# A change to a kernel

A Trainium2 kernel in raw Bass. Each change is traced through the code before it is run; then its result is given, and at the end why.

## The inputs

From the reference program:

~~~python
kernel_name = 'mk_perceiver_d1_seqx_r4_7c4dc3'
~~~

The reference program's inputs, by name, type and shape:

~~~text
x: float32 [1, 128, 256]
ctx_1024: float32 [1, 12544, 256]
L0_xattn_Wq: float32 [256, 256]
L0_xattn_bq: float32 [256]
L0_xattn_Wk: float32 [256, 256]
L0_xattn_bk: float32 [256]
L0_xattn_Wv: float32 [256, 256]
L0_xattn_bv: float32 [256]
L0_attn_w_ln1: float32 [256]
L0_attn_w_ln2: float32 [256]
L0_attn_W_qkvz: float32 [256, 3072]
L0_attn_W_ba: float32 [256, 16]
L0_attn_conv_w: float32 [2048, 4]
L0_attn_dt_bias: float32 [8]
L0_attn_A_log: float32 [8]
L0_attn_gate_norm_w: float32 [128]
L0_attn_W_out: float32 [1024, 256]
L0_attn_W_router: float32 [256, 8]
L0_attn_W_gate_e: float32 [8, 256, 128]
L0_attn_W_up_e: float32 [8, 256, 128]
L0_attn_W_down_e: float32 [8, 128, 256]
L0_ffn_rw1: float32 [256, 1024]
L0_ffn_rb1: float32 [1024]
L0_ffn_rw2: float32 [1024, 8]
L0_ffn_rb2: float32 [8]
L0_ffn_W1: float32 [8, 256, 1024]
L0_ffn_b1: float32 [8, 1024]
L0_ffn_W2: float32 [8, 1024, 256]
L0_ffn_b2: float32 [8, 256]
~~~

## The kernel

This version passes the check below. Parts that the changes do not touch are left out, as marked.

~~~python
from contextlib import ExitStack
import concourse.bass as bass
from concourse import mybir
P = 128
T = 128
D = 256
DC = D // P
S = 12544
GT = 7
NG = S // P // GT
RING = 4
GK = GT * P
HALF = GK // 2
HK, HV = 4, 8
KEY, VAL = HK * P, HV * P
CONV = 2 * KEY + VAL
NCH = CONV // P
E = 8
FF = 1024
FC = FF // P
SLOTS = 4
LEVELS = 7
CHANNELS = (1, 0, 2, 3)
POOL_CHUNKS = 5
BLOCK_LEVEL = 5
V_LEVELS = (4, 5)
LN_EPS, RMS_EPS = 1e-5, 1e-6
NORM = 1.0 / 16.0
F32 = mybir.dt.float32
F32R = mybir.dt.float32r
U32 = mybir.dt.uint32
ALU = mybir.AluOpType
ACT = mybir.ActivationFunctionType
AX = mybir.AxisListType.X
def columns(sizes):
    at, out = 0, {}
    for name, n in sizes:
        out[name] = (at, at + n)
        at += n
    return out, at
EARLY, EARLY_N = columns([
# ... lines 42 to 47 left out
EARLY_CUTS = (0, EARLY["wq"][0], EARLY["wv"][0], EARLY_N)
LATE, LATE_USED = columns([
    ("qkvz", DC * (CONV + VAL)), ("ba", DC * 2 * HV), ("out", HV * D), ("gate", DC * E * P),
    ("up", DC * E * P), ("down", E * D), ("router", DC * E), ("rw1", DC * FF), ("rw2", FC * E)])
EXPERT_N = DC * FF + FC * D
LATE_PARTS = 10
FIRST_PARTS = 5
W_SLOTS = 2
PART_N = -(-LATE_USED // LATE_PARTS)
LATE_N = PART_N * LATE_PARTS
# ... lines 58 to 60 left out
def perceiver(nc, early, late, experts, ctx, ctx_T, bv, b2, out):
    with ExitStack() as stack:
        def sb(name, cols, dt=F32, rows=P):
            return stack.enter_context(nc.sbuf_tensor(name, [rows, cols], dt))
        def sem(name):
            return stack.enter_context(nc.semaphore(name))
        E_sb = sb("early_sb", EARLY_N)
        W_sb = sb("late_sb", LATE_N + W_SLOTS * EXPERT_N)
        with ExitStack() as overlay:
            w2_hi, h_hi = [overlay.enter_context(nc.sbuf_tensor(name, [P, cols], F32R)) for name, cols in
                           (("w2_hi", 2 * FC * D), ("h_hi", 2 * FF))]
        R1 = sb("ring", RING * GT * D)
        def parts(overlay, name, cols):
            return [overlay.enter_context(nc.sbuf_tensor(f"{name}_{part}", [P, cols], F32R)) for part in ("hi", "lo")]
# ... lines 75 to 77 left out
        with ExitStack() as overlay:
            PT = parts(overlay, "probsT", GK)
        with ExitStack() as overlay:
            w2_lo, h_lo = [overlay.enter_context(nc.sbuf_tensor(name, [P, cols], F32R)) for name, cols in
# ... lines 82 to 85 left out
        gateT = R2[0:E, 7168:7168 + P]
        b2_sb = sb("b2_sb", D, rows=E)
        psum = stack.enter_context(nc.psum_tensor("psum", [P, 8, 512], F32))
        bank = [psum[:, i, :] for i in range(8)]
        def early_at(name):
            a, b = EARLY[name]
            return E_sb[:, a:b]
        def late_at(name, **kw):
            a, b = LATE[name]
            return W_sb[:, a:b].rearrange("p (c n) -> p c n", **kw)
        x = early_at("x")
        ident = early_at("ident")
# ... lines 98 to 115 left out
        slots = [W_sb[:, LATE_N + j * EXPERT_N:LATE_N + (j + 1) * EXPERT_N] for j in range(W_SLOTS)]
# ... lines 117 to 119 left out
        G = R2[:, 4096:4096 + D]
# ... lines 121 to 123 left out
        AW = R1[:, 0:2048].rearrange("p (h a t) -> p h a t", h=HV, a=2)
        DT = R1[:, 2048:3072].rearrange("p (h t) -> p h t", h=HV)
        gstrict = R1[:, 3072:4096].rearrange("p (h t) -> p h t", h=HV)
        X = R1[:, 4096:5120].rearrange("p (h t) -> p h t", h=HV)
        Y = R1[:, 5120:6144].rearrange("p (h t) -> p h t", h=HV)
# ... lines 129 to 134 left out
        core = R2[:, 7168:8192].rearrange("p (h t) -> p h t", h=HV)
# ... lines 136 to 142 left out
        h32 = R1[:, 6144:7168].rearrange("p (c t) -> p c t", c=FC)
        hT = [part[:, :].rearrange("p (z c t) -> p z c t", z=2, c=FC) for part in (h_hi, h_lo)]
        w2 = [part[:, :].rearrange("p (z c n) -> p z c n", z=2, c=FC) for part in (w2_hi, w2_lo)]
        warm = sb("warm", P)
        xn = sb("xn", D)
        xT = sb("xT", D)
        QT = R2[:, 6784:7040]
        OT = R2[:, 7040:7296]
        scratch = R2[:, 7680:7936]
        hh = sb("hh", D)
        O = sb("O", D)
# ... lines 154 to 156 left out
        smalls, SMALL_N = columns([
            ("stats", 6), ("mv", 2), ("sd", 2), ("rs", 2), ("qb", 1), ("M", RING), ("mx", 1), ("nb", 2), ("dm", 2),
            ("al", 2), ("rowsum", 2), ("l", 1), ("rl", 1), ("w1p", DC), ("w2p", DC), ("negA", HV), ("beta", HV),
            ("u", HV), ("au", HV), ("sp", HV), ("g", HV), ("ba", 2 * HV), ("n2", 2 * HK), ("kap", HV), ("ki", HK), ("kn", HK), ("eq", HK),
            ("ms", HV), ("f", HV), ("lg", E), ("top", 8), ("w", 2), ("th", 1), ("idf", 8), ("e1", E), ("e2", E),
            ("route", E), ("gate", E), ("eps", 4), ("marks", 8), ("spare", 2)])
        sm = sb("smalls", SMALL_N)
        topi = sb("topi", 8, U32)
        def s_(name, a=0, b=None):
            lo, hi = smalls[name]
            return sm[:, lo + a:(hi if b is None else lo + b)]
        names = """early_in tables_in rows_in late_in out_done
            consts_set warm_set eps_set
            late2_in wqk_in dve_chain act_chain pool_chain conv_v steps_zeroed y_free mx_done l_done out_ready y_ident
            ln_var ln_sd ln_xn ln_T ln_xT q_ready q_done g_ready g_done bv_ready
            ctx_hi ctx_lo probsT_hi scores_ready max_ready exp_done alpha_done probs_transposed probsT_lo pv_done acc_done
            o_T o_copied att_ready
            var1_done sd1_done xz_done xz_T xz_copied_dve xz_copied_act x2_copied_act ba_done ba_read u_ready ln1p_done rates_done gs_done
            proj_bank tap0_done conv_done silu_done z_done zs_done
            beta_done sq_done n2_done n2_read kn_in decay_done exp_decay dt_done gram_done aw_done vT_done bv_done
            y_init x_T x_init t_mm t_done ty_mm y_done delta_mm delta_done o_mm osq_done ms_done f_sd f_done core_dve core_act zo_done raw_v core_T coreT_done
            out_mm h_done hsd_done x2_done x2_T x2_copied_dve lg_mm th_in th_done gu_mm gact_done prod_done prod_T prodT_done
            moe_mm x3_done ln3_sd xf_done xf_T xf_copied r1_mm rel_dve rel_act sc_mm sc_in sc_th gate_done gate_T gateT_done b2_mm
            h_mm w2_hi_done w2_lo_pool w2_lo_dve h_act h_dve h_hi_done h_lo_done y_mm h0_done""".split()
        s = {n: sem(n) for n in names}
        ctx_in = [sem(f"ctx_in{r}") for r in range(RING)]
        ctxT_in = [sem(f"ctxT_in{r}") for r in range(RING)]
        x_done = [sem(f"x_done{r}") for r in range(2)]
        slot_in = [sem(f"slot_in{r}") for r in range(SLOTS)]
        def half(t, c):
            return t[:, c * P:(c + 1) * P]
        def block_pairs(bs):
            return [(slice(r, r + bs), slice(r + bs, r + 2 * bs)) for r in range(0, P, 2 * bs)]
        def slot_full(i, j):
            return i * 16 + 16
        def slot_w2(j):
            return slots[j][:, DC * FF:EXPERT_N].rearrange("p (c n) -> p c n", c=FC)
        block = stack.enter_context(nc.Block())
        @block.sync
        def _(sp):
            def early_part(i, done):
                at = slice(EARLY_CUTS[i], EARLY_CUTS[i + 1])
                sp.dma_start(E_sb[:, at], early[:, at]).then_inc(s[done], 16)
            early_part(0, "early_in")
            early_part(1, "wqk_in")
            sp.dma_start(bv_sb[:, :], bv).then_inc(s["rows_in"], 16)
            sp.dma_start(b2_sb[:, :], b2).then_inc(s["rows_in"], 16)
            ctx_g = ctx.rearrange("(p g t) d -> p g (t d)", p=P, g=NG)
            R1g = R1[:, :].rearrange("p (r n) -> p r n", r=RING)
            def group(g, r):
                sp.dma_start(R1g[:, r, :], ctx_g[:, g, :]).then_inc(ctx_in[r], 16)
            def part(i, done):
                sp.dma_start(W_sb[:, bass.ts(i, PART_N)], late[i, :, :]).then_inc(s[done], 16)
            def group_T(g, r):
                sp.dma_start(ringT[:, r].rearrange("p c k -> p (c k)"), ctx_T[g, :, :]).then_inc(ctxT_in[r], 16)
            def next_T(g, r):
                sp.wait_ge(s["scores_ready"], g + 1)
                group_T(g + RING, r)
            def next_N(g, r):
                sp.wait_ge(s["ctx_lo"], g + 1)
                group(g + RING, r)
            group_T(0, 0)
            group(0, 0)
            early_part(2, "tables_in")
            for r in range(1, RING):
                group_T(r, r)
                group(r, r)
            next_T(0, 0)
            for i in range(NG - RING):
                if i + 1 < NG - RING:
                    next_T(i + 1, (i + 1) % RING)
                next_N(i, i % RING)
                if i % 2 == 0:
                    part(i // 2, "late_in")
            for i in range(FIRST_PARTS, LATE_PARTS):
                part(i, "late2_in")
            sp.wait_ge(s["scores_ready"], NG)
            for j in range(SLOTS):
                if j == W_SLOTS:
                    sp.wait_ge(s["pv_done"], NG)
                sp.dma_start(slots[j], experts[j, :, :]).then_inc(slot_in[j], 16)
            for j in range(SLOTS):
                sp.wait_ge(s["y_mm"], j + 3)
                sp.dma_start(slots[j], experts[SLOTS + j, :, :]).then_inc(slot_in[j], 16)
            sp.wait_ge(s["out_ready"], 1)
            sp.dma_start(out, O[:, :]).then_inc(s["out_done"], 16)
            sp.wait_ge(s["out_done"], 16)
        @block.gpsimd
        def _(pool):
            nc.gpsimd.memset(warm[:, :], 1.0).then_inc(s["warm_set"], 1)
            nc.gpsimd.memset(s_("eps", 0, 1), LN_EPS).then_inc(s["eps_set"], 1)
            nc.gpsimd.memset(s_("eps", 1, 2), LN_EPS * RMS_EPS).then_inc(s["eps_set"], 1)
            nc.gpsimd.memset(s_("eps", 2, 3), RMS_EPS).then_inc(s["eps_set"], 1)
            nc.gpsimd.memset(s_("eps", 3, 4), 1.0).then_inc(s["eps_set"], 1)
            nc.gpsimd.memset(sixteenth[:, :], NORM).then_inc(s["consts_set"], 1)
            nc.gpsimd.memset(O[:, :], 0.0).then_inc(s["consts_set"], 1)
            nc.gpsimd.memset(s_("l"), 0.0).then_inc(s["consts_set"], 1)
            nc.gpsimd.memset(s_("M", 0, 1), -3e38).then_inc(s["consts_set"], 1)
            def ctx_lo_parts(g, r):
                pool.wait_ge(s["ctx_hi"], g + 1)
                nc.gpsimd.tensor_tensor(ctxNv[1][:, r % 2], ring[:, r], ctxNv[0][:, r % 2], ALU.subtract).then_inc(s["ctx_lo"], 1)
            with pool.Fori(0, 3) as i:
                for j in range(RING):
                    ctx_lo_parts(i * RING + j, j)
            for g in range(3 * RING, NG):
                ctx_lo_parts(g, g % RING)
            pool.wait_ge(s["pv_done"], NG)
            pool.wait_ge(s["early_in"], 16)
            nc.gpsimd.tensor_copy(Y, ident.rearrange("p (a t) -> p a t", a=1).to_broadcast([P, HV, P])).then_inc(s["y_ident"], 1)
            for i in range(2):
                nc.gpsimd.memset(steps[i], 0.0).then_inc(s["steps_zeroed"], 1)
            pool.wait_ge(s["tables_in"], 16)
            pool.wait_ge(s["rates_done"], 1)
            nc.gpsimd.tensor_tensor(gstrict, strict.rearrange("p (a t) -> p a t", a=1).to_broadcast([P, HV, T]),
                                    s_("g").rearrange("p (h t) -> p h t", t=1).to_broadcast([P, HV, T]), ALU.mult).then_inc(s["gs_done"], 1)
            for b in range(2):
                pool.wait_ge(s["exp_decay"], b + 1)
                d = DT[:, 4 * b:4 * b + 4, :]
                nc.gpsimd.tensor_tensor(d, d, tri.rearrange("p (a t) -> p a t", a=1).to_broadcast([P, 4, T]), ALU.mult).then_inc(s["dt_done"], 1)
            for b in range(2):
                pool.wait_ge(s["raw_v"], b + 1)
                chunks = slice(2 * HK + 4 * b, 2 * HK + 4 * b + 4)
                for d in range(4):
                    w = conv_w[:, chunks, 3 - d:4 - d].to_broadcast([P, 4, T - d])
                    product = qkvT[:, chunks, :] if d == 0 else tap[:, 4 * b:4 * b + 4, d:T]
                    nc.gpsimd.tensor_tensor(product, rawv[:, 4 * b:4 * b + 4, 0:T - d], w, ALU.mult).then_inc(s["pool_chain"], 1)
                    pool.wait_ge(s["pool_chain"], 6 * b + max(1, 2 * d))
                    if d > 0:
                        nc.gpsimd.tensor_tensor(qkvT[:, chunks, d:T], qkvT[:, chunks, d:T], product, ALU.add)\
                            .then_inc(s["conv_v" if d == 3 else "pool_chain"], 1)
                        pool.wait_ge(s["conv_v"] if d == 3 else s["pool_chain"], b + 1 if d == 3 else 6 * b + 2 * d + 1)
            for lv in range(3, LEVELS):
                pool.wait_ge(s["ty_mm"], 2 * (lv - 2))
                nc.gpsimd.memset(steps[lv % 2], 0.0).then_inc(s["steps_zeroed"], 1)
            with pool.Fori(0, E // SLOTS) as i:
                for j in range(SLOTS):
                    e = i * SLOTS + j
                    pool.wait_ge(s["w2_hi_done"], e + 1)
                    at = slice(0, POOL_CHUNKS)
                    nc.gpsimd.tensor_tensor(w2[1][:, j % 2, at], slot_w2(j)[:, at], w2[0][:, j % 2, at], ALU.subtract).then_inc(s["w2_lo_pool"], 1)
        @block.tensor
        def _(pe):
            def keep_warm(n):
                for _ in range(n):
                    nc.tensor.matmul(bank[7][:, 0:P], warm[:, :], warm[:, :], start=True, stop=True)
            def transposes(pairs, done):
                for o, i in pairs:
                    last = nc.tensor.transpose(o, i, ident)
                last.then_inc(done, 1)
            def wide(o, lhs, rhs, n=DC):
                for c in range(n):
                    last = nc.tensor.matmul(o, lhs(c), rhs(c), start=(c == 0), stop=(c == n - 1))
                return last
# ... lines 310 to 316 left out
            pe.wait_ge(s["consts_set"], 4)
            nc.tensor.matmul(bank[3][:, 0:D], sixteenth[:, :], bv_sb[:, :], start=True, stop=True).then_inc(s["bv_ready"], 1)
            pe.wait_ge(s["ln_xT"], 1)
            for m in range(DC):
# ... lines 321 to 325 left out
            a = EARLY["bk"][0]
            wide(bank[6][:, D:D + 1], lambda c: half(QT, c), lambda c: E_sb[:, a + c:a + c + 1]).then_inc(s["g_ready"], 1)
            def scores(g, r, filled, first=False):
                if not first:
                    pe.wait_ge(s["exp_done"], g - 1)
                pe.wait_ge(ctxT_in[r], filled)
                for hf in range(2):
                    last = wide(bank[2 * (r % 2) + hf][:, 0:HALF], lambda c: G[:, c * P:(c + 1) * P],
                                lambda c: ringT[:, r, c, hf * HALF:(hf + 1) * HALF])
                last.then_inc(s["scores_ready"], 1)
            def probs_transposes(g, first=False):
                pe.wait_ge(s["exp_done"], g + 1)
                if not first:
                    pe.wait_ge(s["probsT_lo"], g * 2)
                for q, tiles in ((0, range(0, 4)), (1, range(4, 7))):
                    transposes([(bank[4 + q][:, (t % 4) * P:(t % 4 + 1) * P], probs[:, t * P:(t + 1) * P]) for t in tiles],
                               s["probs_transposed"])
            def attend(g, r):
                pe.wait_ge(s["acc_done"], g + 1)
                pe.wait_ge(s["ctx_lo"], g + 1)
                terms = [(t, a, b) for tiles in (range(4), range(4, GT)) for a, b in ((0, 0), (1, 0), (0, 1)) for t in tiles]
                for i, (t, a, b) in enumerate(terms):
                    if i == 0:
                        pe.wait_ge(s["probsT_lo"], g * 2 + 1)
                    if i == 4 * 3:
                        pe.wait_ge(s["probsT_lo"], g * 2 + 2)
                    last = nc.tensor.matmul(bank[6 + r % 2][:, 0:D], probsT[a][:, t, :], ctxNv[b][:, r % 2, t, :],
                                            start=(i == 0), stop=(i == len(terms) - 1))
                last.then_inc(s["pv_done"], 1)
# ... lines 355 to 380 left out
            def project(i):
                for k in range(4):
                    n = 4 * CHANNELS[i] + k
                    last = wide(bank[1 + i][:, k * P:(k + 1) * P], lambda c: w_qkvz[:, c, n * P:(n + 1) * P], lambda c: half(xT, c))
                last.then_inc(s["proj_bank"], 1)
            def project_z(b):
                wide(bank[5 + b][:, :], lambda c: half(xT, c),
                     lambda c: w_qkvz[:, c, CONV + 512 * b:CONV + 512 * (b + 1)]).then_inc(s["z_done"], 1)
# ... lines 389 to 401 left out
            def lengths(first):
                for c in range(first, first + HK):
                    last = nc.tensor.matmul(bank[0][:, c:c + 1], squares[:, c, :], ones[:, 0:1], start=True, stop=True)
                last.then_inc(s["n2_done"], 1)
            def gram(k, other):
                o = bank[1 + k // 2][:, (k % 2) * 256 + other * P:(k % 2) * 256 + (other + 1) * P]
                return nc.tensor.matmul(o, qkvT[:, HK + k, :], qkvT[:, HK + k if other == 0 else k, :], start=True, stop=True)
# ... lines 409 to 482 left out
            def core_transposes(b):
                pe.wait_ge(s["core_dve"], b + 1)
                pe.wait_ge(s["core_act"], b + 1)
                transposes([(bank[3 + b][:, k * P:(k + 1) * P], core[:, 4 * b + k, :]) for k in range(4)], s["core_T"])
            def project_out(heads):
                pe.wait_ge(s["coreT_done"], heads[0] // 4 + 1)
                for h in heads:
                    last = nc.tensor.matmul(bank[0][:, 0:D], coreT[:, h, :], w_out[:, h, :], start=(h == 0), stop=(h == HV - 1))
                return last
# ... lines 492 to 502 left out
            pe.wait_ge(s["late2_in"], 16 * (LATE_PARTS - FIRST_PARTS))
            wide(bank[1][:, D:D + E], lambda c: half(xT, c), lambda c: w_router[:, c, :]).then_inc(s["lg_mm"], 1)
            def gate_up(b, o, w):
                wide(bank[o + b][:, :], lambda c: half(xT, c), lambda c: w[:, c, 512 * b:512 * (b + 1)]).then_inc(s["gu_mm"], 1)
            def products(b):
                pe.wait_ge(s["prod_done"], 4 * b + 4)
                transposes([(bank[3 + b][:, k * P:(k + 1) * P], prod[:, 4 * b + k, :]) for k in range(4)], s["prod_T"])
            def downs(experts):
                pe.wait_ge(s["prodT_done"], experts[0] // 4 + 1)
                for e in experts:
                    last = nc.tensor.matmul(bank[0][:, 0:D], prodT[:, e, :], w_down[:, e, :], start=(e == 0), stop=(e == E - 1))
                return last
# ... lines 515 to 531 left out
                if n % 2:
                    last.then_inc(s["r1_mm"], 1)
            for n in range(FC):
                if n % 4 == 0:
                    pe.wait_ge(s["rel_dve"], n // 4 + 1)
                if n % 4 == 2:
                    pe.wait_ge(s["rel_act"], n // 4 + 1)
                last = nc.tensor.matmul(bank[0][:, D:D + E], relT[:, n, :], rw2[:, n, :], start=(n == 0), stop=(n == FC - 1))
            last.then_inc(s["sc_mm"], 1)
            def hidden(i, j):
                w1 = slots[j][:, 0:DC * FF].rearrange("p (c n) -> p c n", c=DC)
                pe.wait_ge(slot_in[j], slot_full(i, j))
                for b in range(2):
                    for k in range(4):
                        n = 4 * b + k
                        last = wide(bank[3 + 2 * (j % 2) + b][:, k * P:(k + 1) * P], lambda c: w1[:, c, n * P:(n + 1) * P], lambda c: half(xT, c))
                    last.then_inc(s["h_mm"], 1)
            def output(i, j):
                e = i * SLOTS + j
                pe.wait_ge(s["y_free"], e + 1)
                pe.wait_ge(s["w2_lo_pool"], e + 1)
                pe.wait_ge(s["w2_lo_dve"], e + 1)
                terms = [(n, a, b) for chunks in (range(4), range(4, FC)) for a, b in ((0, 0), (1, 0), (0, 1)) for n in chunks]
                for t, (n, a, b) in enumerate(terms):
                    if t % 12 == 0:
                        pe.wait_ge(s["h_lo_done"], e * 2 + (t // 12 + 3))
                    last = nc.tensor.matmul(bank[1 + j % 2][:, 0:D], hT[a][:, j % 2, n, :], w2[b][:, j % 2, n, :],
                                            start=(t == 0), stop=(t == len(terms) - 1))
                last.then_inc(s["y_mm"], 1)
            with pe.Fori(0, E // SLOTS) as i:
                hidden(i, 0)
                for j in range(SLOTS):
                    if j < SLOTS - 1:
                        hidden(i, j + 1)
                    output(i, j)
            pe.wait_ge(s["gate_done"], 1)
            nc.tensor.transpose(bank[7][0:E, 0:P], s_("gate"), ident).then_inc(s["gate_T"], 1)
            pe.wait_ge(s["gateT_done"], 1)
            nc.tensor.matmul(bank[0][:, 0:D], gateT[:, :], b2_sb[:, :], start=True, stop=True).then_inc(s["b2_mm"], 1)
        @block.scalar
        def _(act):
            chain = [0]
            def link(ins):
                chain[0] += 1
                ins.then_inc(s["act_chain"], 1)
                act.wait_ge(s["act_chain"], chain[0])
            act.wait_ge(s["eps_set"], 4)
            nc.scalar.activation(s_("spare", 0, 1), s_("eps", 3, 4), ACT.Sqrt).then_inc(s["act_chain"], 1)
            chain[0] += 1
            act.wait_ge(s["early_in"], 16)
            act.wait_ge(s["ln_var"], 1)
            nc.scalar.activation(s_("sd", 0, 1), s_("mv", 1, 2), ACT.Sqrt, bias=s_("eps", 0, 1)).then_inc(s["ln_sd"], 1)
            nc.scalar.activation(s_("negA"), early_at("A_log"), ACT.Exp)
            act.wait_ge(s["q_ready"], 1)
            a = EARLY["bq"][0]
            for m in range(DC):
                nc.scalar.activation(QT[:, m * P:(m + 1) * P], bank[5][:, m * P:(m + 1) * P], ACT.Identity,
                                     bias=E_sb[:, a + m:a + m + 1]).then_inc(s["q_done"], 1)
            def exps(g, r, first=False):
                act.wait_ge(s["max_ready"], g + 1)
                if not first:
                    act.wait_ge(s["probs_transposed"], g * 2)
                act.wait_ge(s["acc_done"], g + 1)
                b = r % 2
                nc.scalar.activation(probs[:, :].rearrange("p (z k) -> p z k", z=2), psum[:, 2 * b:2 * b + 2, 0:HALF], ACT.Exp,
                                     bias=s_("nb", b, b + 1), accum_out=s_("rowsum", b, b + 1)).then_inc(s["exp_done"], 1)
                nc.scalar.activation(s_("al", b, b + 1), s_("M", (r + 1) % RING, (r + 1) % RING + 1), ACT.Exp, scale=-1.0,
                                     bias=s_("M", r, r + 1)).then_inc(s["alpha_done"], 1)
            def ctx_hi_parts(g, r, filled, first=False):
                act.wait_ge(ctx_in[r], filled)
                if not first:
                    act.wait_ge(s["pv_done"], g - 1)
                nc.scalar.activation(ctxNv[0][:, r % 2], ring[:, r], ACT.Copy).then_inc(s["ctx_hi"], 1)
            def probs_hi_parts(g, first=False):
                if not first:
                    act.wait_ge(s["pv_done"], g)
                for q, tiles in ((0, 4), (1, 3)):
                    act.wait_ge(s["probs_transposed"], g * 2 + (q + 1))
                    nc.scalar.activation(probsT[0][:, 4 * q:4 * q + tiles, :], bank[4 + q][:, 0:tiles * P].rearrange("p (t q) -> p t q", q=T),
                                         ACT.Copy).then_inc(s["probsT_hi"], 1)
            ctx_hi_parts(0, 0, 16, first=True)
            ctx_hi_parts(1, 1, 16, first=True)
# ... lines 614 to 622 left out
            act.wait_ge(s["o_T"], 1)
            nc.scalar.activation(OT[:, :], bank[0][:, 0:D], ACT.Copy).then_inc(s["o_copied"], 1)
            act.wait_ge(s["var1_done"], 1)
            nc.scalar.activation(s_("sd", 1, 2), s_("mv", 1, 2), ACT.Sqrt, bias=s_("eps", 1, 2), scale=1.0 + RMS_EPS).then_inc(s["sd1_done"], 1)
            nc.scalar.activation(s_("sd", 0, 1), s_("mv", 1, 2), ACT.Sqrt, bias=s_("eps", 0, 1)).then_inc(s["sd1_done"], 1)
            act.wait_ge(s["xz_T"], 1)
            nc.scalar.activation(half(xT, 1), bank[6][:, 0:P], ACT.Copy, scale=s_("w1p", 1, 2)).then_inc(s["xz_copied_act"], 1)
            link(nc.scalar.activation(s_("spare", 1, 2), s_("eps", 3, 4), ACT.Exp))
            act.wait_ge(s["tables_in"], 16)
# ... lines 632 to 658 left out
            def silu_v(b):
                act.wait_ge(s["conv_v"], b + 1)
                at = slice(2 * HK + 4 * b, 2 * HK + 4 * b + 4)
                nc.scalar.activation(qkvT[:, at, :], qkvT[:, at, :], ACT.Silu).then_inc(s["silu_done"], 1)
            def copy_x(lv):
                act.wait_ge(s["x_T"], 2 * lv + 1)
                nc.scalar.activation(X[:, 0:4, :], bank[3][:, :].rearrange("p (h t) -> p h t", h=4), ACT.Copy).then_inc(x_done[0], 1)
# ... lines 666 to 682 left out
            for b in range(2):
                act.wait_ge(s["delta_mm"], b + 1)
                nc.scalar.activation(delta[:, 4 * b:4 * b + 4, :], bank[3 + b][:, :].rearrange("p (h t) -> p h t", h=4), ACT.Copy).then_inc(s["delta_done"], 1)
            act.wait_ge(s["o_mm"], 1)
            nc.scalar.activation(squares[:, 0:4, :], bank[5][:, :].rearrange("p (h t) -> p h t", h=4), ACT.Square).then_inc(s["osq_done"], 1)
# ... lines 688 to 704 left out
            act.wait_ge(s["x2_T"], 1)
            nc.scalar.activation(half(xT, 1), bank[2][:, 0:P], ACT.Copy, scale=s_("w2p", 1, 2)).then_inc(s["x2_copied_act"], 1)
            link(nc.scalar.activation(scratch[:, :], hh[:, :], ACT.Square, accum_out=s_("sd", 0, 1)))
            nc.scalar.activation(s_("sd", 1, 2), s_("sd", 0, 1), ACT.Sqrt, scale=1.0 / D, bias=s_("eps", 2, 3)).then_inc(s["hsd_done"], 1)
            act.wait_ge(s["th_in"], 1)
            nc.scalar.activation(s_("th"), s_("dm", 0, 1), ACT.Tanh, scale=0.5).then_inc(s["th_done"], 1)
# ... lines 711 to 715 left out
            for b in range(2):
                act.wait_ge(s["prod_T"], b + 1)
                nc.scalar.activation(prodT[:, 4 * b:4 * b + 4, :], bank[3 + b][:, :].rearrange("p (h t) -> p h t", h=4), ACT.Copy).then_inc(s["prodT_done"], 1)
            act.wait_ge(s["x3_done"], 1)
            nc.scalar.activation(s_("sd", 0, 1), s_("mv", 1, 2), ACT.Sqrt, bias=s_("eps", 0, 1)).then_inc(s["ln3_sd"], 1)
            a = EARLY["rb1"][0]
            for i in (1, 3):
                act.wait_ge(s["r1_mm"], i + 1)
                for n in (2 * i, 2 * i + 1):
                    last = nc.scalar.activation(relT[:, n, :], half(bank[3 + i], n % 2), ACT.Relu, bias=E_sb[:, a + n:a + n + 1])
                last.then_inc(s["rel_act"], 1)
            act.wait_ge(s["sc_in"], 1)
            nc.scalar.activation(s_("th"), s_("dm", 0, 1), ACT.Tanh, scale=0.5).then_inc(s["sc_th"], 1)
            a = EARLY["b1"][0]
            act.wait_ge(s["moe_mm"], 1)
            with act.Fori(0, E // SLOTS) as i:
                for j in range(SLOTS):
                    e = i * SLOTS + j
                    act.wait_ge(slot_in[j], slot_full(i, j))
                    act.wait_ge(s["y_mm"], e + 1)
                    nc.scalar.activation(w2[0][:, j % 2], slot_w2(j), ACT.Copy).then_inc(s["w2_hi_done"], 1)
                    act.wait_ge(s["h_mm"], e * 2 + 1)
                    act.wait_ge(s["h_lo_done"], e * 2 + 1)
                    for k in range(4):
                        last = nc.scalar.activation(h32[:, k, :], bank[3 + 2 * (j % 2)][:, k * P:(k + 1) * P], ACT.Relu,
                                                    bias=E_sb[:, bass.ds(i * (SLOTS * FC) + (a + j * FC + k), 1)])
                    last.then_inc(s["h_act"], 1)
                    act.wait_ge(s["h_act"], e + 1)
                    nc.scalar.activation(hT[0][:, j % 2, 0:4, :], h32[:, 0:4, :], ACT.Copy).then_inc(s["h_hi_done"], 1)
                    act.wait_ge(s["h_dve"], e + 1)
                    nc.scalar.activation(hT[0][:, j % 2, 4:8, :], h32[:, 4:8, :], ACT.Copy).then_inc(s["h_hi_done"], 1)
            act.wait_ge(s["gate_T"], 1)
            nc.scalar.activation(gateT[:, :], bank[7][0:E, 0:P], ACT.Copy).then_inc(s["gateT_done"], 1)
        @block.vector
        def _(dve):
            V = nc.vector
            chain = [0]
            def link(ins):
                chain[0] += 1
                ins.then_inc(s["dve_chain"], 1)
                dve.wait_ge(s["dve_chain"], chain[0])
            def moments(t):
                link(V.bn_stats(s_("stats"), t))
                return V.bn_aggr(s_("mv"), s_("stats"))
            V.memset(s_("marks", 0, 1), 0.0).then_inc(s["y_free"], 2)
            V.memset(s_("marks", 1, 2), 0.0).then_inc(s["y_mm"], 2)
            V.memset(s_("marks", 5, 6), 0.0).then_inc(s["h_lo_done"], 2)
            V.memset(s_("marks", 2, 3), 0.0).then_inc(s["acc_done"], 2)
            dve.wait_ge(s["early_in"], 16)
            moments(x).then_inc(s["ln_var"], 1)
            dve.wait_ge(s["ln_sd"], 1)
            link(V.reciprocal(s_("rs", 0, 1), s_("sd", 0, 1)))
            V.tensor_scalar(xn[:, :], x, s_("mv", 0, 1), s_("rs", 0, 1), ALU.subtract, ALU.mult).then_inc(s["ln_xn"], 1)
            V.tensor_scalar(s_("w1p"), early_at("w_ln1"), 1.0, None, ALU.add).then_inc(s["dve_chain"], 1)
            V.tensor_scalar(s_("w2p"), early_at("w_ln2"), 1.0, None, ALU.add).then_inc(s["dve_chain"], 1)
            chain[0] += 2
            dve.wait_ge(s["ln_T"], 1)
            V.tensor_copy(xT[:, :], bank[4][:, 0:D]).then_inc(s["ln_xT"], 1)
            dve.wait_ge(s["bv_ready"], 1)
            V.tensor_tensor(xb[:, :], bank[3][:, 0:D], x, ALU.add).then_inc(s["g_done"], 1)
            dve.wait_ge(s["g_ready"], 1)
            V.tensor_copy(s_("qb"), bank[6][:, D:D + 1]).then_inc(s["g_done"], 1)
# ... lines 778 to 780 left out
            def maxima(g, r):
                b = r % 2
                dve.wait_ge(s["scores_ready"], g + 1)
                V.tensor_reduce(s_("mx"), psum[:, 2 * b:2 * b + 2, 0:HALF], mybir.AxisListType.XY, ALU.max).then_inc(s["mx_done"], 1)
                dve.wait_ge(s["mx_done"], g * 2 + 1)
                new = s_("M", (r + 1) % RING, (r + 1) % RING + 1)
                V.tensor_scalar(new, s_("mx"), s_("qb"), s_("M", r, r + 1), ALU.add, ALU.max).then_inc(s["mx_done"], 1)
                dve.wait_ge(s["mx_done"], g * 2 + 2)
                V.tensor_scalar(s_("nb", b, b + 1), new, -1.0, s_("qb"), ALU.mult, ALU.add).then_inc(s["max_ready"], 1)
            def accumulate(g, b):
                dve.wait_ge(s["pv_done"], g + 1)
                dve.wait_ge(s["acc_done"], g + 2)
                V.scalar_tensor_tensor(O[:, :], O[:, :], s_("al", b, b + 1), bank[6 + b][:, 0:D], ALU.mult, ALU.add).then_inc(s["acc_done"], 1)
            def sums(g, b, first=False):
                dve.wait_ge(s["exp_done"], g + 1)
                dve.wait_ge(s["alpha_done"], g + 1)
                if not first:
                    dve.wait_ge(s["l_done"], g)
                V.tensor_scalar(s_("l"), s_("l"), s_("al", b, b + 1), s_("rowsum", b, b + 1), ALU.mult, ALU.add).then_inc(s["l_done"], 1)
            def probs_lo_parts(g):
                for q, tiles in ((0, 4), (1, 3)):
                    dve.wait_ge(s["probsT_hi"], g * 2 + (q + 1))
                    V.tensor_tensor(probsT[1][:, 4 * q:4 * q + tiles, :], bank[4 + q][:, 0:tiles * P].rearrange("p (t q) -> p t q", q=T),
                                    probsT[0][:, 4 * q:4 * q + tiles, :], ALU.subtract).then_inc(s["probsT_lo"], 1)
            maxima(0, 0)
            maxima(1, 1)
# ... lines 807 to 839 left out
            link(V.scalar_tensor_tensor(s_("sp"), s_("u"), 0.0, s_("au"), ALU.max, ALU.add))
            V.scalar_tensor_tensor(s_("g"), s_("sp"), -1.0, s_("negA"), ALU.mult, ALU.mult).then_inc(s["rates_done"], 1)
            def taps(i):
                dve.wait_ge(s["tap0_done"], i + 1)
                for d in (1, 2, 3):
                    for k in range(4):
                        n = 4 * CHANNELS[i] + k
                        last = V.scalar_tensor_tensor(qkvT[:, n, d:T], bank[1 + i][:, k * P:(k + 1) * P - d], conv_w[:, n, 3 - d:4 - d],
                                                      qkvT[:, n, d:T], ALU.mult, ALU.add)
                        last.then_inc(s["conv_done" if d == 3 and k == 3 else "dve_chain"], 1)
                    chain[0] += 4 if d < 3 else 3
                    dve.wait_ge(s["dve_chain"], chain[0])
# ... lines 852 to 887 left out
                def first(t, b, z):
                    return t[:, 4 * b:4 * b + 4, :].rearrange("p h (n z w) -> p h n z w", z=2, w=bs)[:, :, :, z, :]
                def four(t):
                    return t.rearrange("p (h n w) -> p h n w", h=4, w=bs)
# ... lines 892 to 916 left out
            for b in range(2):
# ... lines 918 to 935 left out
                chain[0] += 1
            dve.wait_ge(s["h0_done"], 1)
            dve.wait_ge(s["out_mm"], 1)
            V.tensor_tensor(hh[:, :], bank[0][:, 0:D], h0[:, :], ALU.add).then_inc(s["h_done"], 1)
            dve.wait_ge(s["h_done"], 1)
            dve.wait_ge(s["x2_T"], 1)
            V.tensor_scalar(half(xT, 0), bank[1][:, 0:P], s_("w2p", 0, 1), None, ALU.mult).then_inc(s["x2_copied_dve"], 1)
            dve.wait_ge(s["hsd_done"], 1)
            V.reciprocal(s_("rs", 0, 1), s_("sd", 1, 2)).then_inc(s["x2_done"], 1)
            dve.wait_ge(s["x2_done"], 1)
            link(V.tensor_tensor(xh[:, :], x1[:, :], hh[:, :], ALU.add))
            def gates(out, half_tanh, tanh_done, scale):
                link(V.max(s_("top"), s_("lg")))
                link(V.max_index(topi[:, :], s_("top"), s_("lg")))
                V.tensor_scalar(s_("dm", 0, 1), s_("top", 0, 1), s_("top", 1, 2), scale, ALU.subtract, ALU.mult).then_inc(s[half_tanh], 1)
                link(V.tensor_copy(s_("idf"), topi[:, :]))
                link(V.tensor_scalar(s_("e1"), early_at("iota"), s_("idf", 0, 1), None, ALU.is_equal))
                link(V.tensor_scalar(s_("e2"), early_at("iota"), s_("idf", 1, 2), None, ALU.is_equal))
                dve.wait_ge(s[tanh_done], 1)
                link(V.tensor_scalar(s_("w", 0, 1), s_("th"), 0.5, 0.5, ALU.mult, ALU.add))
                link(V.tensor_scalar(s_("w", 1, 2), s_("th"), -0.5, 0.5, ALU.mult, ALU.add))
                link(V.tensor_scalar(s_("e1"), s_("e1"), s_("w", 0, 1), None, ALU.mult))
                return V.scalar_tensor_tensor(out, s_("e2"), s_("w", 1, 2), s_("e1"), ALU.mult, ALU.add)
# ... lines 959 to 973 left out
            link(V.reciprocal(s_("rs", 0, 1), s_("sd", 0, 1)))
            V.tensor_scalar(xn[:, :], O[:, :], s_("mv", 0, 1), s_("rs", 0, 1), ALU.subtract, ALU.mult).then_inc(s["xf_done"], 1)
            dve.wait_ge(s["xf_T"], 1)
            V.tensor_copy(xT[:, :], bank[1][:, 0:D]).then_inc(s["xf_copied"], 1)
            a = EARLY["rb1"][0]
            for i in (0, 2):
                dve.wait_ge(s["r1_mm"], i + 1)
                for n in (2 * i, 2 * i + 1):
                    last = V.tensor_scalar(relT[:, n, :], half(bank[3 + i], n % 2), E_sb[:, a + n:a + n + 1], 0.0, ALU.add, ALU.max)
                last.then_inc(s["rel_dve"], 1)
            dve.wait_ge(s["sc_mm"], 1)
            link(V.tensor_tensor(s_("lg"), bank[0][:, D:D + E], early_at("rb2"), ALU.add))
            gates(s_("gate"), "sc_in", "sc_th", 1.0).then_inc(s["gate_done"], 1)
            dve.wait_ge(s["gate_done"], 1)
            a = EARLY["b1"][0]
            gcol = smalls["gate"][0]
            def add_output(i, j):
                e = i * SLOTS + j
                dve.wait_ge(s["y_mm"], e + 3)
                dve.wait_ge(s["y_free"], e + 2)
                V.scalar_tensor_tensor(O[:, :], bank[1 + j % 2][:, 0:D], sm[:, bass.ds(i * SLOTS + (gcol + j), 1)], O[:, :], ALU.mult, ALU.add)\
                    .then_inc(s["y_free"], 1)
            with dve.Fori(0, E // SLOTS) as i:
                for j in range(SLOTS):
                    e = i * SLOTS + j
                    at = slice(POOL_CHUNKS, FC)
                    dve.wait_ge(s["w2_hi_done"], e + 1)
                    V.tensor_tensor(w2[1][:, j % 2, at], slot_w2(j)[:, at], w2[0][:, j % 2, at], ALU.subtract).then_inc(s["w2_lo_dve"], 1)
                    dve.wait_ge(s["h_mm"], e * 2 + 2)
                    dve.wait_ge(s["h_lo_done"], e * 2 + 2)
                    for k in range(4, FC):
                        last = V.tensor_scalar(h32[:, k, :], bank[4 + 2 * (j % 2)][:, (k - 4) * P:(k - 3) * P],
                                               E_sb[:, bass.ds(i * (SLOTS * FC) + (a + j * FC + k), 1)], 0.0, ALU.add, ALU.max)
                    last.then_inc(s["h_dve"], 1)
                    for b in range(2):
                        at = slice(4 * b, 4 * b + 4)
                        dve.wait_ge(s["h_hi_done"], e * 2 + (b + 1))
                        V.tensor_tensor(hT[1][:, j % 2, at, :], h32[:, at, :], hT[0][:, j % 2, at, :], ALU.subtract).then_inc(s["h_lo_done"], 1)
                    if j > 0:
                        add_output(i, j - 1)
                add_output(i, SLOTS - 1)
            dve.wait_ge(s["y_free"], E + 2)
            dve.wait_ge(s["b2_mm"], 1)
            V.tensor_tensor(O[:, :], bank[0][:, 0:D], O[:, :], ALU.add).then_inc(s["out_ready"], 1)
def _chunks(w):
    k, n = w.shape
    return w.reshape(k // P, P, n).transpose(1, 0, 2).reshape(P, -1)
def _constants():
    import numpy as np
    s, t = np.arange(P)[:, None], np.arange(P)[None, :]
    out = {
        "ident": (s == t), "tri": (s <= t), "strict": (s > t),
        "m0": (s == 2 * np.arange(P // 2)[None, :]),
# ... lines 1027 to 1035 left out
def kernel(**inputs):
# ... lines 1037 to 1041 left out
    def rows(v):
        return np.broadcast_to(v[None, :], (P, v.shape[0]))
    def cols(v):
        return v.reshape(-1, P).T
# ... lines 1046 to 1056 left out
    def by_input(w):
        return w.transpose(1, 0, 2).reshape(w.shape[1], -1)
    w1, w2 = a["L0_ffn_W1"], a["L0_ffn_W2"]
    experts = np.stack([np.concatenate([_chunks(w1[k]), _chunks(w2[k])], axis=1) for k in range(E)])
# ... lines 1061 to 1075 left out
    args = [nc.dram_tensor(k, v.shape, mybir.dt.from_np(v.dtype), kind="ExternalInput").ap() for k, v in arrays.items()]
    args.append(nc.dram_tensor("out_0", (1, T, D), F32, kind="ExternalOutput").ap().rearrange("b t d -> (b t) d"))
# ... lines 1078 to 1081 left out
~~~

## The check

Each version is built for the chip and then run in the instruction-level simulator with its race detector on. The run must end, and the outputs must be finite and agree with the reference within bounds. A version can fail by a data race, a semaphore race, a deadlock, NaN or inf, wrong values, a read of memory that it has not written, or a refusal by the build. The simulator fills memory that was never written with NaN and refuses most reads of bytes that still belong to an earlier tile. The race detector takes semaphore waits and drains, with what follows from them, as order. Queue order serves between TensorE's matmuls and transposes, except in the row-tile case below; on another engine it does not order a compute instruction's write after an earlier compute instruction's read, whatever the distance. It also counts as data races, when nothing orders them, two engines on one PSUM bank and 32-partition quadrant, reads included; two matmuls from different row tiles of one tiling mode into one bank and quadrant; and two Pool instructions in which different Q7 cores both read or both write the same 16 partitions, the cores being counted from each operand's start partition. A wait on an engine's compute instruction covers its earlier compute instructions. Most reads of SBUF or PSUM bytes last written under another tensor's name are refused, padding included.

## Change 1, to the kernel above

~~~diff
--- before.py
+++ after.py
@@ -24,6 +24,7 @@
 POOL_CHUNKS = 5
 BLOCK_LEVEL = 5
 V_LEVELS = (4, 5)
+HIDDEN_BANKS = ((3, 4), (5, 6), (0, 7))
 LN_EPS, RMS_EPS = 1e-5, 1e-6
 NORM = 1.0 / 16.0
 F32 = mybir.dt.float32
@@ -177,20 +178,25 @@
             y_init x_T x_init t_mm t_done ty_mm y_done delta_mm delta_done o_mm osq_done ms_done f_sd f_done core_dve core_act zo_done raw_v core_T coreT_done
             out_mm h_done hsd_done x2_done x2_T x2_copied_dve lg_mm th_in th_done gu_mm gact_done prod_done prod_T prodT_done
             moe_mm x3_done ln3_sd xf_done xf_T xf_copied r1_mm rel_dve rel_act sc_mm sc_in sc_th gate_done gate_T gateT_done b2_mm
-            h_mm w2_hi_done w2_lo_pool w2_lo_dve h_act h_dve h_hi_done h_lo_done y_mm h0_done""".split()
+            h_mm w2_hi_done w2_lo_pool w2_lo_dve h_act h_dve h_hi_done h_lo_done y_mm h0_done b2_added""".split()
         s = {n: sem(n) for n in names}
         ctx_in = [sem(f"ctx_in{r}") for r in range(RING)]
         ctxT_in = [sem(f"ctxT_in{r}") for r in range(RING)]
         x_done = [sem(f"x_done{r}") for r in range(2)]
-        slot_in = [sem(f"slot_in{r}") for r in range(SLOTS)]
+        w1_in = [sem(f"w1_in{r}") for r in range(SLOTS)]
+        w2_in = [sem(f"w2_in{r}") for r in range(SLOTS)]
         def half(t, c):
             return t[:, c * P:(c + 1) * P]
         def block_pairs(bs):
             return [(slice(r, r + bs), slice(r + bs, r + 2 * bs)) for r in range(0, P, 2 * bs)]
-        def slot_full(i, j):
-            return i * 16 + 16
-        def slot_w2(j):
-            return slots[j][:, DC * FF:EXPERT_N].rearrange("p (c n) -> p c n", c=FC)
+        def slot_full(e):
+            return e // SLOTS * 16 + 16
+        def slot_w1(e):
+            return slots[e % SLOTS][:, 0:DC * FF].rearrange("p (c n) -> p c n", c=DC)
+        def slot_w2(e):
+            return slots[e % SLOTS][:, DC * FF:EXPERT_N].rearrange("p (c n) -> p c n", c=FC)
+        def hidden_bank(e, b):
+            return bank[HIDDEN_BANKS[e % 3][b]]
         block = stack.enter_context(nc.Block())
         @block.sync
         def _(sp):
@@ -209,6 +215,12 @@
                 sp.dma_start(W_sb[:, bass.ts(i, PART_N)], late[i, :, :]).then_inc(s[done], 16)
             def group_T(g, r):
                 sp.dma_start(ringT[:, r].rearrange("p c k -> p (c k)"), ctx_T[g, :, :]).then_inc(ctxT_in[r], 16)
+            def expert_w1(e):
+                at = slice(0, DC * FF)
+                sp.dma_start(slots[e % SLOTS][:, at], experts[e, :, at]).then_inc(w1_in[e % SLOTS], 16)
+            def expert_w2(e):
+                at = slice(DC * FF, EXPERT_N)
+                sp.dma_start(slots[e % SLOTS][:, at], experts[e, :, at]).then_inc(w2_in[e % SLOTS], 16)
             def next_T(g, r):
                 sp.wait_ge(s["scores_ready"], g + 1)
                 group_T(g + RING, r)
@@ -234,10 +246,14 @@
             for j in range(SLOTS):
                 if j == W_SLOTS:
                     sp.wait_ge(s["pv_done"], NG)
-                sp.dma_start(slots[j], experts[j, :, :]).then_inc(slot_in[j], 16)
-            for j in range(SLOTS):
-                sp.wait_ge(s["y_mm"], j + 3)
-                sp.dma_start(slots[j], experts[SLOTS + j, :, :]).then_inc(slot_in[j], 16)
+                expert_w1(j)
+                expert_w2(j)
+            for e in range(SLOTS, E):
+                sp.wait_ge(s["h_mm"], 2 * (e - SLOTS) + 2)
+                expert_w1(e)
+                sp.wait_ge(s["w2_lo_pool"], e - SLOTS + 1)
+                sp.wait_ge(s["w2_lo_dve"], e - SLOTS + 1)
+                expert_w2(e)
             sp.wait_ge(s["out_ready"], 1)
             sp.dma_start(out, O[:, :]).then_inc(s["out_done"], 16)
             sp.wait_ge(s["out_done"], 16)
@@ -288,12 +304,10 @@
             for lv in range(3, LEVELS):
                 pool.wait_ge(s["ty_mm"], 2 * (lv - 2))
                 nc.gpsimd.memset(steps[lv % 2], 0.0).then_inc(s["steps_zeroed"], 1)
-            with pool.Fori(0, E // SLOTS) as i:
-                for j in range(SLOTS):
-                    e = i * SLOTS + j
-                    pool.wait_ge(s["w2_hi_done"], e + 1)
-                    at = slice(0, POOL_CHUNKS)
-                    nc.gpsimd.tensor_tensor(w2[1][:, j % 2, at], slot_w2(j)[:, at], w2[0][:, j % 2, at], ALU.subtract).then_inc(s["w2_lo_pool"], 1)
+            for e in range(E):
+                pool.wait_ge(s["w2_hi_done"], e + 1)
+                at = slice(0, POOL_CHUNKS)
+                nc.gpsimd.tensor_tensor(w2[1][:, e % 2, at], slot_w2(e)[:, at], w2[0][:, e % 2, at], ALU.subtract).then_inc(s["w2_lo_pool"], 1)
         @block.tensor
         def _(pe):
             def keep_warm(n):
@@ -538,16 +552,15 @@
                     pe.wait_ge(s["rel_act"], n // 4 + 1)
                 last = nc.tensor.matmul(bank[0][:, D:D + E], relT[:, n, :], rw2[:, n, :], start=(n == 0), stop=(n == FC - 1))
             last.then_inc(s["sc_mm"], 1)
-            def hidden(i, j):
-                w1 = slots[j][:, 0:DC * FF].rearrange("p (c n) -> p c n", c=DC)
-                pe.wait_ge(slot_in[j], slot_full(i, j))
+            def hidden(e):
+                w1 = slot_w1(e)
+                pe.wait_ge(w1_in[e % SLOTS], slot_full(e))
                 for b in range(2):
                     for k in range(4):
                         n = 4 * b + k
-                        last = wide(bank[3 + 2 * (j % 2) + b][:, k * P:(k + 1) * P], lambda c: w1[:, c, n * P:(n + 1) * P], lambda c: half(xT, c))
+                        last = wide(hidden_bank(e, b)[:, k * P:(k + 1) * P], lambda c: w1[:, c, n * P:(n + 1) * P], lambda c: half(xT, c))
                     last.then_inc(s["h_mm"], 1)
-            def output(i, j):
-                e = i * SLOTS + j
+            def output(e):
                 pe.wait_ge(s["y_free"], e + 1)
                 pe.wait_ge(s["w2_lo_pool"], e + 1)
                 pe.wait_ge(s["w2_lo_dve"], e + 1)
@@ -555,19 +568,22 @@
                 for t, (n, a, b) in enumerate(terms):
                     if t % 12 == 0:
                         pe.wait_ge(s["h_lo_done"], e * 2 + (t // 12 + 3))
-                    last = nc.tensor.matmul(bank[1 + j % 2][:, 0:D], hT[a][:, j % 2, n, :], w2[b][:, j % 2, n, :],
+                    last = nc.tensor.matmul(bank[1 + e % 2][:, 0:D], hT[a][:, e % 2, n, :], w2[b][:, e % 2, n, :],
                                             start=(t == 0), stop=(t == len(terms) - 1))
                 last.then_inc(s["y_mm"], 1)
-            with pe.Fori(0, E // SLOTS) as i:
-                hidden(i, 0)
-                for j in range(SLOTS):
-                    if j < SLOTS - 1:
-                        hidden(i, j + 1)
-                    output(i, j)
+            hidden(0)
+            hidden(1)
             pe.wait_ge(s["gate_done"], 1)
-            nc.tensor.transpose(bank[7][0:E, 0:P], s_("gate"), ident).then_inc(s["gate_T"], 1)
+            nc.tensor.transpose(bank[2][0:E, D:D + P], s_("gate"), ident).then_inc(s["gate_T"], 1)
+            pe.wait_ge(s["sc_in"], 1)
+            hidden(2)
+            output(0)
             pe.wait_ge(s["gateT_done"], 1)
-            nc.tensor.matmul(bank[0][:, 0:D], gateT[:, :], b2_sb[:, :], start=True, stop=True).then_inc(s["b2_mm"], 1)
+            nc.tensor.matmul(bank[2][:, D:2 * D], gateT[:, :], b2_sb[:, :], start=True, stop=True).then_inc(s["b2_mm"], 1)
+            for e in range(1, E):
+                if e + 2 < E:
+                    hidden(e + 2)
+                output(e)
         @block.scalar
         def _(act):
             chain = [0]
@@ -728,24 +744,23 @@
             nc.scalar.activation(s_("th"), s_("dm", 0, 1), ACT.Tanh, scale=0.5).then_inc(s["sc_th"], 1)
             a = EARLY["b1"][0]
             act.wait_ge(s["moe_mm"], 1)
-            with act.Fori(0, E // SLOTS) as i:
-                for j in range(SLOTS):
-                    e = i * SLOTS + j
-                    act.wait_ge(slot_in[j], slot_full(i, j))
-                    act.wait_ge(s["y_mm"], e + 1)
-                    nc.scalar.activation(w2[0][:, j % 2], slot_w2(j), ACT.Copy).then_inc(s["w2_hi_done"], 1)
-                    act.wait_ge(s["h_mm"], e * 2 + 1)
-                    act.wait_ge(s["h_lo_done"], e * 2 + 1)
-                    for k in range(4):
-                        last = nc.scalar.activation(h32[:, k, :], bank[3 + 2 * (j % 2)][:, k * P:(k + 1) * P], ACT.Relu,
-                                                    bias=E_sb[:, bass.ds(i * (SLOTS * FC) + (a + j * FC + k), 1)])
-                    last.then_inc(s["h_act"], 1)
-                    act.wait_ge(s["h_act"], e + 1)
-                    nc.scalar.activation(hT[0][:, j % 2, 0:4, :], h32[:, 0:4, :], ACT.Copy).then_inc(s["h_hi_done"], 1)
-                    act.wait_ge(s["h_dve"], e + 1)
-                    nc.scalar.activation(hT[0][:, j % 2, 4:8, :], h32[:, 4:8, :], ACT.Copy).then_inc(s["h_hi_done"], 1)
-            act.wait_ge(s["gate_T"], 1)
-            nc.scalar.activation(gateT[:, :], bank[7][0:E, 0:P], ACT.Copy).then_inc(s["gateT_done"], 1)
+            for e in range(E):
+                act.wait_ge(w2_in[e % SLOTS], slot_full(e))
+                act.wait_ge(s["y_mm"], e + 1)
+                nc.scalar.activation(w2[0][:, e % 2], slot_w2(e), ACT.Copy).then_inc(s["w2_hi_done"], 1)
+                act.wait_ge(s["h_mm"], e * 2 + 1)
+                act.wait_ge(s["h_lo_done"], e * 2 + 1)
+                for k in range(4):
+                    n = a + e * FC + k
+                    last = nc.scalar.activation(h32[:, k, :], hidden_bank(e, 0)[:, k * P:(k + 1) * P], ACT.Relu, bias=E_sb[:, n:n + 1])
+                last.then_inc(s["h_act"], 1)
+                act.wait_ge(s["h_act"], e + 1)
+                nc.scalar.activation(hT[0][:, e % 2, 0:4, :], h32[:, 0:4, :], ACT.Copy).then_inc(s["h_hi_done"], 1)
+                act.wait_ge(s["h_dve"], e + 1)
+                nc.scalar.activation(hT[0][:, e % 2, 4:8, :], h32[:, 4:8, :], ACT.Copy).then_inc(s["h_hi_done"], 1)
+                if e == 0:
+                    act.wait_ge(s["gate_T"], 1)
+                    nc.scalar.activation(gateT[:, :], bank[2][0:E, D:D + P], ACT.Copy).then_inc(s["gateT_done"], 1)
         @block.vector
         def _(dve):
             V = nc.vector
@@ -986,35 +1001,33 @@
             gates(s_("gate"), "sc_in", "sc_th", 1.0).then_inc(s["gate_done"], 1)
             dve.wait_ge(s["gate_done"], 1)
             a = EARLY["b1"][0]
-            gcol = smalls["gate"][0]
-            def add_output(i, j):
-                e = i * SLOTS + j
+            def add_output(e):
                 dve.wait_ge(s["y_mm"], e + 3)
                 dve.wait_ge(s["y_free"], e + 2)
-                V.scalar_tensor_tensor(O[:, :], bank[1 + j % 2][:, 0:D], sm[:, bass.ds(i * SLOTS + (gcol + j), 1)], O[:, :], ALU.mult, ALU.add)\
-                    .then_inc(s["y_free"], 1)
-            with dve.Fori(0, E // SLOTS) as i:
-                for j in range(SLOTS):
-                    e = i * SLOTS + j
-                    at = slice(POOL_CHUNKS, FC)
-                    dve.wait_ge(s["w2_hi_done"], e + 1)
-                    V.tensor_tensor(w2[1][:, j % 2, at], slot_w2(j)[:, at], w2[0][:, j % 2, at], ALU.subtract).then_inc(s["w2_lo_dve"], 1)
-                    dve.wait_ge(s["h_mm"], e * 2 + 2)
-                    dve.wait_ge(s["h_lo_done"], e * 2 + 2)
-                    for k in range(4, FC):
-                        last = V.tensor_scalar(h32[:, k, :], bank[4 + 2 * (j % 2)][:, (k - 4) * P:(k - 3) * P],
-                                               E_sb[:, bass.ds(i * (SLOTS * FC) + (a + j * FC + k), 1)], 0.0, ALU.add, ALU.max)
-                    last.then_inc(s["h_dve"], 1)
-                    for b in range(2):
-                        at = slice(4 * b, 4 * b + 4)
-                        dve.wait_ge(s["h_hi_done"], e * 2 + (b + 1))
-                        V.tensor_tensor(hT[1][:, j % 2, at, :], h32[:, at, :], hT[0][:, j % 2, at, :], ALU.subtract).then_inc(s["h_lo_done"], 1)
-                    if j > 0:
-                        add_output(i, j - 1)
-                add_output(i, SLOTS - 1)
-            dve.wait_ge(s["y_free"], E + 2)
-            dve.wait_ge(s["b2_mm"], 1)
-            V.tensor_tensor(O[:, :], bank[0][:, 0:D], O[:, :], ALU.add).then_inc(s["out_ready"], 1)
+                V.scalar_tensor_tensor(O[:, :], bank[1 + e % 2][:, 0:D], s_("gate", e, e + 1), O[:, :], ALU.mult, ALU.add)\
+                    .then_inc(s["y_free" if e < E - 1 else "out_ready"], 1)
+            for e in range(E):
+                at = slice(POOL_CHUNKS, FC)
+                dve.wait_ge(s["w2_hi_done"], e + 1)
+                V.tensor_tensor(w2[1][:, e % 2, at], slot_w2(e)[:, at], w2[0][:, e % 2, at], ALU.subtract).then_inc(s["w2_lo_dve"], 1)
+                dve.wait_ge(s["h_mm"], e * 2 + 2)
+                dve.wait_ge(s["h_lo_done"], e * 2 + 2)
+                for k in range(4, FC):
+                    n = a + e * FC + k
+                    last = V.tensor_scalar(h32[:, k, :], hidden_bank(e, 1)[:, (k - 4) * P:(k - 3) * P], E_sb[:, n:n + 1], 0.0, ALU.add, ALU.max)
+                last.then_inc(s["h_dve"], 1)
+                for b in range(2):
+                    at = slice(4 * b, 4 * b + 4)
+                    dve.wait_ge(s["h_hi_done"], e * 2 + (b + 1))
+                    V.tensor_tensor(hT[1][:, e % 2, at, :], h32[:, at, :], hT[0][:, e % 2, at, :], ALU.subtract).then_inc(s["h_lo_done"], 1)
+                if e > 0:
+                    add_output(e - 1)
+                if e == 1:
+                    dve.wait_ge(s["b2_mm"], 1)
+                    dve.wait_ge(s["y_free"], 3)
+                    V.tensor_tensor(O[:, :], bank[2][:, D:2 * D], O[:, :], ALU.add).then_inc(s["b2_added"], 1)
+                    dve.wait_ge(s["b2_added"], 1)
+            add_output(E - 1)
 def _chunks(w):
     k, n = w.shape
     return w.reshape(k // P, P, n).transpose(1, 0, 2).reshape(P, -1)
~~~

### Trace

1. The diff, hunk by hunk.
- Constants: `HIDDEN_BANKS = ((3, 4), (5, 6), (0, 7))`.
- Names: semaphore `b2_added`. `slot_in` is split into `w1_in` and `w2_in`, and the slot helpers take `e` instead of `(i, j)`. `hidden_bank(e, b)` is new.
- SP: two DMAs per expert. Reloads wait on `h_mm` for W1 and on `w2_lo_pool`/`w2_lo_dve` for W2, instead of on `y_mm`.
- Pool: the loop is unrolled.
- TensorE: `hidden` runs two experts ahead. The gate transpose moves to `bank[2][0:E, D:D + P]` and the b2 product to `bank[2][:, D:2 * D]`, both early.
- ScalarE: unrolled. The `gateT` copy moves to the end of e = 0.
- VectorE: unrolled. The b2 add moves to e = 1, and the last `add_output` increments `out_ready`.

2. Slot reloads. Expert 4's W1 goes to slot 0 after `h_mm` >= 2, which is hidden(0) b=1 finished, so PE has read W1 of expert 0. Its W2 goes after `w2_lo_pool` >= 1 and `w2_lo_dve` >= 1. Both subtractions follow `w2_hi_done` >= 1, ScalarE's read of the slot. All three readers of W2 are therefore covered. For e = 7 the values are `h_mm` >= 8 and `w2_lo_*` >= 4, the same pattern. The columns 0:DC*FF and DC*FF:EXPERT_N are disjoint and together fill the slot.

3. Do two DMAs share a semaphore while in flight? `w1_in[0]` gets 16 from expert 0 and 32 from expert 4. The second is issued only after `h_mm` >= 2, which follows PE's wait for 16. `w2_in[0]` likewise follows ScalarE's wait. `slot_full(e)` gives 16 for 0..3 and 32 for 4..7. The counts are exact.

4. Hidden banks at the start. hidden(0) writes banks 3 and 4, hidden(1) banks 5 and 6. The `relT` readers of banks 3..6 are complete, because the score matmuls wait `rel_dve` and `rel_act` up to 2. hidden(2) writes banks 0 and 7. The last VectorE read of bank 0 is the `lg` add, linked before `sc_in`, and PE has also waited `gate_done`. Bank 7's printed late use is only PE's. This closes.

5. Reuse: trip e = 1 runs hidden(3) into banks 3 and 4, last read for expert 0. PE has run output(0), whose t = 12 wait is `h_lo_done` >= 4. That is VectorE's second low part of expert 0, behind `h_hi_done` >= 2, behind both ReLU passes. In a middle trip e = 4, hidden(6) takes banks 3 and 4 of expert 3, after output(3) waited `h_lo_done` >= 10, that is 2 + 8. The last prefetch is hidden(7) at e = 5. No hole there.

6. Deadlock around the gate. PE needs `gate_done` after hidden(1). VectorE needs `sc_th`, which ScalarE issues before its expert loop. ScalarE at the end of e = 0 waits `gate_T`, which PE issues before hidden(2). PE then needs `gateT_done` after output(0), and output(0) needs `h_lo_done` 3 and 4, which do not depend on `gateT`. VectorE at e = 1 waits `b2_mm`, issued right after output(0). ScalarE's e = 1 needs `h_mm` >= 3 and `h_lo_done` >= 3, both available. No cycle.

7. `gateT` is R2[0:8, 7168:7296], now written while the experts run. `w2_lo` and `h_lo` hold 4096 + 2048 = 6144 columns. The lines naming R2's allocation are left out, so their exact base is not confirmed, but the printed layout keeps 7168 beyond 6144 if they share a base. Nothing is concluded from the unseen part. The operands of the b2 matmul are [8, 128] and [8, 256], output 256 fp32 columns ending at 512, within one bank.

8. Accumulate bits in bank 2. The b2 matmul is one start/stop group. output(1)'s first matmul has `start=True`, which clears bits over the whole bank but leaves the data in D:2D. No group is open across another, so values are kept.

9. Who may touch bank 2 at the same time? The gate transpose is read by ScalarE, and PE's next write there, the b2 matmul, waits `gateT_done` >= 1. That pair is ordered. Next, the b2 result is read by VectorE: `V.tensor_tensor(O[:, :], bank[2][:, D:2 * D], O[:, :], ALU.add)`, after `b2_mm` >= 1 and `y_free` >= 3. PE's next bank 2 write after b2 is output(1), to `bank[1 + e % 2][:, 0:D]` with e = 1, so bank 2. Does output(1) wait for the read?

10. The waits of output(1): `y_free` >= 2, met by the initial memset increment of 2. `w2_lo_pool` >= 2 and `w2_lo_dve` >= 2, where VectorE issues the latter at the top of e = 1. `h_lo_done` >= 5: it starts at 2, is 4 after expert 0 and 5 after the b = 0 low part of expert 1. The twelfth matmul waits 6. All these increments come before the b2 add in VectorE's order. None follows it. `b2_added` is waited only by VectorE itself.

11. The other direction: does VectorE's b2 add wait for output(1) to end? `add_output(0)` waits `y_mm` >= 3, which is 2 + output(0). `b2_mm` precedes output(1). `y_mm` >= 4 is first waited in `add_output(1)`, at e = 2, after the add. So neither order holds.

12. Timing by hand: VectorE raises `h_lo_done` to 5 and 6, then does `add_output(0)`, then the b2 add. PE, with hidden(3) done, starts 24 matmuls into bank 2 on 5. These are all four quadrants of one bank, PE write against VectorE read. Different columns do not help: the Trainium skill's PSUM page says the collision goes by bank and quadrant, not by address, and raises an error.

13. Remaining places. Output(3) needs `y_free` >= 4, which is add_output(1), after the b2 add, so only output(1) is exposed. `O` updates: add_output(1) waits `y_free` >= 3 and follows the `b2_added` wait. add_output(7) waits `y_free` >= 9, reached by 2 + 7. `out_ready` gets a single increment. These are sound.

14. Weighing: builds, no deadlock, counts agree, values would be right but for the overlap. The one fault is output(1) on bank 2 against the b2 add's read, with no wait in either direction. A race detector that counts two engines on one PSUM bank and quadrant should report it, whatever the timing. Forecast: a data race.

Verdict before the run: it fails with a data race (chance of passing: 4 in 100).

### Result

The version failed with a data race.

~~~text
PsumBankConflict: PSUM bank conflict (core 0): PE WRITE(psum) and the earlier DVE READ(psum) both use PSUM bank 2, partitions 0-31, and nothing orders them: the earlier instruction is DVE instruction #273 and engine PE is only synchronized with DVE instructions through #270.
Prior Instruction I-2260 : DVE TensorTensor wait:S[y_free]>=3 out=[dt.float32@O_set:[[256, 128], [1, 256]]] in=[dt.float32@psum_set+1280:[[4096, 128], [1, 256]], dt.float32@O_set:[[256, 128], [1, 256]]] op=AluOpType.add  update:S[b2_added]++1
Current Instruction I-1131 :  PE Matmult wait:S[h_lo_done]>=5 out=[dt.float32@psum_set+1024:[[4096, 128], [1, 256]]] in=[dt.float32r@w2_hi_set+2048:[[4096, 128], [1, 256]], dt.float32r@h_hi_set+1024:[[2048, 128], [1, 128]]] start_tensor_calc=True stop_tensor_calc=False tile_size=(128, 128) tile_position=(0, 0) 
~~~

## Trying a fix

Steps 9 to 12 found it: DVE #273 (I-2260) is the b2 add reading bank 2, and I-1131 is output(1)'s first matmul. PE is synchronized only through DVE #270. PE must wait for `b2_added` >= 1 between hidden(3) and output(1), which keeps the prefetch.

~~~diff
--- before.py
+++ after.py
@@ -584,4 +584,6 @@
                 if e + 2 < E:
                     hidden(e + 2)
+                if e == 1:
+                    pe.wait_ge(s["b2_added"], 1)
                 output(e)
         @block.scalar
~~~

The new wait orders the b2 read before every matmul of output(1). The added risk is a deadlock, but the add needs only `b2_mm`, output(0) and the split of expert 1, whose hidden banks are filled by hidden(1); none needs output(1). `b2_added` gets its single increment, so the count 1 is exact. Later bank 2 writes wait on `y_free`. A second fault resting on left-out lines remains the smaller risk. Chance of passing: 92 in 100.

The patched version passed the check.

The run confirms that the wait removes the reported race and brings no deadlock or other fault in the simulator; the patched version was not run on a chip. The patch cures the fault. It gives up the overlap of `output(1)` with expert 1's second low part, `add_output(0)` and the b2 add. Doing both adds before VectorE's low parts at `e == 1` would likely also order the pair through `h_lo_done`, but was not run.

## Why change 1 failed

The deciding rule, in the check and in the Trainium skill's PSUM page, counts bank and quadrant, so disjoint columns do not help. Before the change the b2 product went to bank 0, away from the output banks 1 and 2, and came after the whole expert loop, so no later matmul could meet the read of it.

A chip could be harmed too: by that page, an overlapping PE write and VectorE read raise `PSUM_COLLISION` and can corrupt the read. Nothing orders the pair, though whether they overlap was not run on a chip.

The trace in hindsight. Steps 9 to 12 decided it, and the message names exactly that pair. Step 10 is false where it says "The twelfth matmul waits 6": the wait is at `t % 12 == 0`, so at t = 12, the thirteenth matmul. Step 12's "starts 24 matmuls into bank 2 on 5" is loose for the same reason: twelve go on 5 and the rest on 6. Step 10 also counts all the increments in VectorE's order, but `w2_lo_pool` is raised by Pool, behind `w2_hi_done` alone, which does not wait for the b2 add either. The conclusion stands, as t = 0 already conflicts. Step 7 rested on left-out lines for the placement of `w2_lo` and `h_lo` and said so. The patched version keeps the same `gateT` address and passes, which settles the doubt for the check. The values `h_lo_done` >= 10 for output(3) in step 5 and `y_free` >= 9 for `add_output(7)` in step 13 hold.

To carry over. When a side result is moved into the unused columns of a PSUM bank that a loop also writes, check that TensorE's next write to the same bank and quadrants, in whatever columns, is ordered after the other engine's read of the result, because the conflict goes by bank and quadrant and not by column.
